# A change to a kernel

A Trainium2 kernel in Tile for eight cores. Each change is traced through the code before it is run; then its result is given, and at the end why.

## The inputs

From the reference program:

~~~python
kernel_name = 'mk_adj_preln_d2_adj_r2_7ee320'
~~~

The reference program's inputs, by name, type and shape, before any split over the cores:

~~~text
x: bfloat16 [8192, 128]
adj: bfloat16 [8192, 8192]
L0_gnn_W: bfloat16 [128, 128]
L0_gnn_b: bfloat16 [128]
L1_gnn_gcn_w: bfloat16 [128, 128]
L1_gnn_gcn_b: bfloat16 [128]
L1_gnn_ln_g: bfloat16 [128]
L1_gnn_ln_b: bfloat16 [128]
L1_gnn_w_in: bfloat16 [128, 512]
L1_gnn_conv_w: bfloat16 [256, 4]
L1_gnn_conv_b: bfloat16 [256]
L1_gnn_w_xp: bfloat16 [256, 40]
L1_gnn_w_dt: bfloat16 [8, 256]
L1_gnn_b_dt: bfloat16 [256]
L1_gnn_A_log: bfloat16 [256, 16]
L1_gnn_D_skip: bfloat16 [256]
L1_gnn_w_out: bfloat16 [256, 128]
~~~

## The kernel

This version passes the check below. Parts that the changes do not touch are left out, as marked.

~~~python
from collections import deque
import numpy as np
import concourse.bass as bass
import concourse.tile as tile
from concourse import mybir
from concourse.masks import make_identity
BF = mybir.dt.bfloat16
F32 = mybir.dt.float32
AF = mybir.ActivationFunctionType
ALU = mybir.AluOpType
PSUM = bass.MemoryType.PSUM
def input_shard_spec():
    return {}
def kernel(tc, ins, outs):
    nc = tc.nc
    V, S, G, T = nc.vector, nc.scalar, nc.gpsimd, nc.tensor
    x, adj, out = ins["x"], ins["adj"], outs[0]
    W0, b0 = ins["L0_gnn_W"], ins["L0_gnn_b"]
    gcn_w, gcn_b = ins["L1_gnn_gcn_w"], ins["L1_gnn_gcn_b"]
    ln_g, ln_b = ins["L1_gnn_ln_g"], ins["L1_gnn_ln_b"]
    w_in, conv_w, conv_b = ins["L1_gnn_w_in"], ins["L1_gnn_conv_w"], ins["L1_gnn_conv_b"]
    w_xp, w_dt, b_dt = ins["L1_gnn_w_xp"], ins["L1_gnn_w_dt"], ins["L1_gnn_b_dt"]
# ... lines 23 to 27 left out
    NW = len(waves)
    wof = {b: (w, j) for w, bl in enumerate(waves) for j, b in enumerate(bl)}
    NB = [len(bl) for bl in waves]
    rv = [nc.dram_tensor(f"rv{b}", [4, 16, 8, 128], BF, kind="Internal") for b in range(8)]
    bcr = [nc.dram_tensor(f"bcr{b}", [32, 8, 128], BF, kind="Internal") for b in range(8)]
    oall = [nc.dram_tensor(f"oall{b}", [8, 128, 128], BF, kind="Internal") for b in range(8)]
    mask_c = nc.inline_tensor(np.array([[0.0]] + [[1.0]] * 7, np.float32))
    per = tc.alloc_tile_pool(name="per", bufs=1)
    big = tc.alloc_tile_pool(name="big", bufs=1)
    BB = 64 * 128 * 2
    adjT = [big.tile([128, 64, NB[w] * 128], BF, name=f"adjT{w}", offset=waves[w][0] * BB) for w in range(NW)]
    haloT = per.tile([128, 64, 24], BF, name="haloT")
    h2all = per.tile([128, 8, 1024], BF, name="h2all")
    x1 = per.tile([128, 8, 128], F32, name="x1")
    ident = per.tile([128, 128], BF, name="ident")
    identf = per.tile([128, 128], F32, name="identf")
    yr = [per.tile([128, 2, 128], BF, name=f"yr{b}") for b in range(8)]
    drecv = [y[0:8, :, :].rearrange("p h t -> p (h t)").bitcast(F32) for y in yr]
    epsc = per.tile([128, 2], F32, name="epsc")
    WT = per.tile([128, 128], BF, name="WT")
    gw = per.tile([128, 128], BF, name="gw")
    b0bc = per.tile([128, 128], BF, name="b0bc")
    Wk = per.tile([128, 4, 256], BF, name="Wk")
    wz = per.tile([128, 256], BF, name="wz")
    wbc = per.tile([128, 2, 32], BF, name="wbc")
    wo = per.tile([128, 2, 128], BF, name="wo")
    vec = per.tile([128, 15], F32, name="vec")
    vb = per.tile([128, 9], BF, name="vb")
    Asc = per.tile([128, 4], F32, name="Asc")
    mask = per.tile([128, 1], F32, name="mask")
    selY = per.tile([128, 32], BF, name="selY")
    Cm = per.tile([128, 128], BF, name="Cm")
    J1 = per.tile([128, 128], BF, name="J1")
    dinv_own = per.tile([128, 8], F32, name="dinv_own")
    dinv = per.tile([128, 8, 8], F32, name="dinv")
    rr = per.tile([128, 8], F32, name="rr")
    h3h = per.tile([128, 24], BF, name="h3h")
    W2 = per.tile([128, 2, 256], BF, name="W2")
    mb = per.tile([128, 1], F32, name="mb")
    SO = 7 * BB
    wnat = big.tile([128, 128], BF, name="wnat", offset=SO)
    wxc = big.tile([128, 256], BF, name="wxc", offset=SO + 256)
    cwb = big.tile([128, 1024], BF, name="cwb", offset=SO + 768)
    wxp = big.tile([128, 2, 40], BF, name="wxp", offset=SO + 3072)
    wdt = big.tile([8, 256], BF, name="wdt", offset=SO + 3328)
    wxT = big.tile([8, 2, 128], BF, name="wxT", offset=SO + 3840)
    av = big.tile([128, 4], BF, name="av", offset=SO + 2816)
    ae = big.tile([128, 4], F32, name="ae", offset=SO + 2848)
    gb, gv, bv = vec[:, 0:1], vec[:, 1:2], vec[:, 2:3]
    cb, ncb, zb, nzb, bdt, Dk = vec[:, 3:5], vec[:, 5:7], vec[:, 7:9], vec[:, 9:11], vec[:, 11:13], vec[:, 13:15]
    hp = tc.alloc_tile_pool(name="hp", bufs=1)
    hall = hp.tile([128, 8, 1024], BF, name="hall")
    xo = hp.tile([128, 8, 128], BF, name="xo")
    h0 = hp.tile([128, 8, 128], BF, name="h0")
    shared = [hall[:], h2all[:]] + [y[:] for y in yr]
    shared += [t[:, :, :, :] for t in rv] + [t[:, :, :] for t in bcr] + [t[:, :, :] for t in oall]
    with tc.collective(replica_groups=[list(range(8))], shared_outs=shared, sems=16 + 4 * 8) as cc, tc.manual_schedule():
        sems = list(cc.sems)
        make_identity(nc, ident[:])
        make_identity(nc, identf[:])
# ... lines 88 to 90 left out
        G.tensor_tensor(Cm[:], ident[:], J1[:], op=ALU.subtract)
        idv = ident[:].rearrange("p (g d) -> p g d", g=4)
        G.tensor_add(selY[:], idv[:, 0, :], idv[:, 1, :])
        G.tensor_add(selY[:], selY[:], idv[:, 2, :])
        G.tensor_add(selY[:], selY[:], idv[:, 3, :])
        with tc.tile_pool(name="warm", bufs=1, space=PSUM) as wps:
            wt_ = wps.tile([128, 128], BF, name="wt_")
            for _ in range(40):
                T.transpose(wt_[:], ident[:], ident[:])
        def rstd(dst, src, eps):
            S.activation(dst, src, AF.Ln, bias=epsc[:, 0:1] if eps == 1e-5 else epsc[:, 1:2])
            S.activation(dst, dst, AF.Exp, scale=-0.5)
        lp = tc.alloc_tile_pool(name="ln0", bufs=1)
        xv = x[:, :].rearrange("(b c p) m -> c p b m", c=8, p=128)
        st0 = lp.tile([128, 8, 6], F32, name="st0")
        mv0 = lp.tile([128, 8, 2], F32, name="mv0")
# ... lines 107 to 117 left out
        def send_h0(p):
            sl = slice(p * 256, p * 256 + 256)
            sm_ = sems[0] if p == 0 else sems[12 + p]
            inc = cc.remote_dma_broadcast_einops(hall[:, :, sl], h0[:, 2 * p:2 * p + 2, :].rearrange("p b f -> p (b f)"),
                                                 remote_sem=sm_, repeat="R p c -> S p R c")
            cc.wait_inc(sm_, inc, acquire=[hall[:, :, sl]])
        Av = A_log[:, :].rearrange("(h s p) (g i) -> s h g p i", h=2, s=8, g=4)
        small = deque([
# ... lines 126 to 144 left out
        def load_small():
            if small:
                o, i = small.popleft()
                nc.sync.dma_start(out=o, in_=i)
        def setup_t(ps):
            T.transpose(ps[:, 0:64].bitcast(BF), wnat[:], ident[:])
            for h in range(2):
                T.transpose(ps[0:8, 64 + h * 64:128 + h * 64].bitcast(BF), wxp[:, h, 0:8], ident[:])
            V.tensor_copy(WT[:], ps[:, 0:64].bitcast(BF))
            V.tensor_copy(wxT[:].rearrange("p h c -> p (h c)"), ps[0:8, 64:192].bitcast(BF))
        def setup_wk(k):
            cwv = cwb[:].rearrange("p (c k) -> p k c", k=4)
            G.tensor_tensor(Wk[:, k, :], wxc[:], cwv[:, k, :], op=ALU.mult)
        def setup_wbc():
            for h in range(2):
                for w in range(2):
                    G.tensor_copy(wbc[:, h, :].rearrange("p (g w i) -> p w g i", g=4, w=2)[:, w, :, :],
                                  wxp[:, h, 8 + 16 * w:24 + 16 * w].rearrange("p (g i) -> p g i", g=4))
        def setup_w2(ps):
            for h in range(2):
                T.matmul(ps[:, h * 256:h * 256 + 256], lhsT=wxT[:, h, :], rhs=wdt[:], start=True, stop=True)
            V.tensor_copy(W2[:].rearrange("p h c -> p (h c)"), ps[:])
        def setup_vec():
            V.tensor_copy(vec[:, 0:3], vb[:, 0:3])
            V.tensor_copy(bdt, vb[:, 7:9])
            S.activation(ae[:], av[:], AF.Exp)
            V.tensor_scalar(Asc[:], ae[:], -1.0, 0.0, op0=ALU.mult, op1=ALU.add)
            V.tensor_scalar(mb[:], mask[:], -1.0, bv, op0=ALU.add, op1=ALU.mult)
        def setup_bias(ps):
            lb = vb[:, 2:3]
            for h in range(2):
# ... lines 176 to 185 left out
        acc0 = tc.alloc_tile_pool(name="acc0", bufs=1, space=PSUM)
        a0A = acc0.tile([128, 4, 128], F32, name="a0A")
        a0B = acc0.tile([128, 2, 128], F32, name="a0B")
        a0C = acc0.tile([128, 2, 128], F32, name="a0C")
        a0 = [a0A[:, 0:2, :], a0A[:, 2:4, :], a0B[:], a0C[:]]
        npool = tc.alloc_tile_pool(name="nat", bufs=5)
        sm = tc.alloc_tile_pool(name="sm", bufs=2)
        tps = tc.alloc_tile_pool(name="tp", bufs=2, space=PSUM)
        dps = tc.alloc_tile_pool(name="dps", bufs=1, space=PSUM)
        def hblk(c, b):
            return hall[:, c, b * 128:(b + 1) * 128]
        def arhs(q, b):
            w, j = wof[b]
            return adjT[w][:, q, j * 128:(j + 1) * 128]
        started = set()
        def mm0(s, p):
            bank = (0, 0, 0, 0, 1, 1, 2, 2)[p]
            first = bank not in started
            started.add(bank)
            for c in range(8):
                T.matmul(a0[p // 2][:, p % 2, :], lhsT=hblk(c, s), rhs=arhs(s * 8 + c, p), start=first and c == 0,
                         stop=(s == 7 and c == 7), skip_group_check=True)
        pend = deque()
        def drain(n):
            while pend and n > 0:
                mm0(*pend.popleft())
                n -= 1
        dsums = {}
        def load(b, kc):
            nt = npool.tile([128, 2048], BF, name="nt")
            cs = slice(kc * 2048, kc * 2048 + 2048)
            nc.sync.dma_start(out=nt[:], in_=adv[bass.ds(pid, 1), b, :, cs].rearrange("a p m -> (a p) m"))
            return nt
        hnat = big.tile([24, 8192], BF, name="hnat", offset=6 * BB)
        def load_halo():
            nc.sync.dma_start(out=hnat[0:3, :], in_=adh[bass.ds((pid + 63) % 64, 1), 125:128, :].rearrange("a p m -> (a p) m"))
            nc.sync.dma_start(out=hnat[3:24, :], in_=adh[bass.ds(pid + 7, 7, step=8), 125:128, :])
        jkA = h2all[:, 0:2, :].rearrange("p c f -> p (c f)")
        jkD = h2all[:, 2:4, :].rearrange("p c f -> p (c f)")
        def degree(b, kc, nt):
            if kc == 0:
                dsums[b] = sm.tile([128, 5], F32, name="dp")
# ... lines 228 to 238 left out
        def transp(b, kc, nt):
            pt = tps.tile([128, 16, 128], BF, name="pt")
            pts[b, kc] = pt
            rows = 128 if b < 8 else 24
            for c in range(16):
                o = c * 128 + (kc * 2048 if b == 8 else 0)
                T.transpose(pt[:, c, 0:rows], nt[0:rows, o:o + 128], ident[0:rows, 0:rows])
        def evac(b, kc):
            pt = pts.pop((b, kc))
            qs = slice(kc * 16, kc * 16 + 16)
            if b < 8:
                w, j = wof[b]
                V.tensor_copy(adjT[w][:, qs, j * 128:(j + 1) * 128], pt[:])
            else:
                V.tensor_copy(haloT[:, qs, :], pt[:, :, 0:24])
        def sum_d(b):
            dsum = sm.tile([128, 1], F32, name="dsum")
# ... lines 256 to 258 left out
            rss[b] = sm.tile([128, 1], F32, name="rs")
# ... lines 260 to 262 left out
        rss = {}
        def prescale(lo, hi):
            sb = sqd[:, lo:hi].unsqueeze(2).to_broadcast([128, hi - lo, 128])
            G.tensor_tensor(x1[:, lo:hi, :], xo[:, lo:hi, :], sb, op=ALU.mult)
            G.tensor_tensor(Bb[:, lo:hi, :], b0bc[:].unsqueeze(1).to_broadcast([128, hi - lo, 128]), sb, op=ALU.mult)
        sqd = lp.tile([128, 8], F32, name="sqd")
        epd = lp.tile([128, 8], F32, name="epd")
        Bb = lp.tile([128, 8, 128], BF, name="Bb")
        drt = {}
        def send_pe(b):
            drt[b] = dps.tile([128, 512], F32, name="dr")
            T.matmul(drt[b][0:1, 0:128], lhsT=rss[b][:], rhs=identf[:], start=True, stop=True)
        def send_d(b):
            dsend = sm.tile([1, 128], F32, name="dsend")
            V.tensor_copy(dsend[:], drt.pop(b)[0:1, 0:128])
            inc = cc.remote_dma_broadcast_einops(drecv[b], dsend[:], remote_sem=sems[1 + b],
                                                 repeat="R p c -> S (R p) c")
            cc.wait_inc(sems[1 + b], inc, acquire=[drecv[b]])
        def recv_pe(b):
            drt[b] = dps.tile([128, 512], F32, name="dr")
            T.transpose(drt[b][:, 128:136], drecv[b], identf[0:8, 0:8])
        def recv_d(b):
            V.tensor_copy(dinv[:, b, :], drt.pop(b)[:, 128:136])
            if b == 7:
                for c in range(8):
                    V.tensor_scalar(hblk(c, b), hblk(c, b), dinv[:, b, c:c + 1], 0.0, op0=ALU.mult, op1=ALU.add)
            else:
                hb = hall[:, :, b * 128:(b + 1) * 128]
                G.tensor_tensor(hb, hb, dinv[:, b, :].unsqueeze(2).to_broadcast([128, 8, 128]), op=ALU.mult)
        known, loaded = [], []
        def know(b):
            known.append(b)
            for p in loaded:
                pend.append((b, p))
        def have(b):
            loaded.append(b)
            for k in known:
                pend.append((k, b))
# ... lines 301 to 303 left out
        def load_upto(n):
            nonlocal nload
            while nload < min(n, 32):
                nts[order[nload]] = load(*order[nload])
                nload += 1
# ... lines 309 to 314 left out
        for t, (b, kc) in enumerate(order):
# ... lines 316 to 351 left out
            if t == 11:
                setup_t(dps.tile([128, 512], F32, name="dr"))
# ... lines 354 to 357 left out
            if t == 15:
                setup_w2(dps.tile([128, 512], F32, name="dr"))
            if t == 23:
                setup_bias(dps.tile([128, 512], F32, name="dr"))
# ... lines 362 to 365 left out
        def by_p():
            rest = sorted(pend, key=lambda sp: sp[1])
            pend.clear()
            pend.extend(rest)
# ... lines 370 to 384 left out
        st = lp.tile([128, 8, 6], F32, name="st1")
        mv = lp.tile([128, 8, 2], F32, name="mv1")
        h2 = h0
        s0 = lp.tile([128, 8, 128], BF, name="s0")
        def epi(p):
            bs = (2 * p, 2 * p + 1)
            po = tps.tile([128, 2, 128], F32, name="po", tag="pt")
# ... lines 392 to 409 left out
            inc = cc.remote_dma_broadcast_einops(h2all[:, :, sl], h2[:, pr, :].rearrange("p b f -> p (b f)"),
                                                 remote_sem=sems[9 + p], repeat="R p c -> S p R c")
            cc.wait_inc(sems[9 + p], inc, acquire=[h2all[:, :, sl]])
        drain(len([1 for sp in pend if sp[1] < 4]))
        for b in range(4):
# ... lines 415 to 435 left out
        fr = tc.alloc_tile_pool(name="fr", bufs=1, reuse_waits="tile")
        keep = tc.alloc_tile_pool(name="keep", bufs=1, reuse_waits="tile")
        sc = tc.alloc_tile_pool(name="sc", bufs=2, reuse_waits="tile")
        ps = tc.alloc_tile_pool(name="ps1", bufs=1, space=PSUM, reuse_waits="tile")
        uD, sz = {}, {}
        l1q, a1s = deque(), {}
        def l1_start(w):
            n = NB[w] * 128
            a1s[w] = ps.tile([128, 256], F32, name="a1")
            def one(q):
                b, c = q // 8, q % 8
                T.matmul(a1s[w][:, 0:n], lhsT=h2all[:, c, b * 128:(b + 1) * 128], rhs=adjT[w][:, q, :],
                         start=(q == 0), stop=(q == 63))
            for q in range(64):
                l1q.append((one, q))
        def l1fill(k):
            while k > 0 and l1q:
                f, q = l1q.popleft()
                f(q)
                k -= 1
        def front(w):
            bl, nb_ = waves[w], NB[w]
            n = nb_ * 128
            m = n + 24 if w == 0 else n
            fills = ([5, 6, 24, 24, 64] if w == 0 else [4, 4, 14, 14, 28]) if w < 2 else [0] * 5
            if w == 0:
                l1_start(0)
                a1h = ps.tile([128, 256], F32, name="a1h", tag="HX")
                for q in range(64):
                    b, c = q // 8, q % 8
                    l1fill(1)
                    T.matmul(a1h[:, 0:24], lhsT=h2all[:, c, b * 128:(b + 1) * 128], rhs=haloT[:, q, :],
                             start=(q == 0), stop=(q == 63))
            l1fill(100)
            a1 = a1s[w]
            s1 = fr.tile([128, 256], BF, name="s1")
            S.activation(s1[:, 0:n], a1[:, 0:n], AF.Copy)
            if w == 0:
                S.activation(s1[:, n:m], a1h[:, 0:24], AF.Copy)
            if w + 1 < NW:
                l1_start(w + 1)
            hps = ps.tile([128, 256], F32, name="hps", tag="HX")
            T.matmul(hps[:, 0:m], lhsT=gw[:], rhs=s1[:, 0:m], start=True, stop=True)
            l1fill(fills[0])
            hr = fr.tile([128, 256], BF, name="hr")
            S.activation(hr[:, 0:m], hps[:, 0:m], AF.Relu, bias=gb)
            yield
            cv = ps.tile([128, 2, 256], F32, name="cv", tag="HC")
            cen, var = cv[:, 0, :], cv[:, 1, :]
            T.matmul(cen[:, 0:m], lhsT=Cm[:], rhs=hr[:, 0:m], start=True, stop=True, skip_group_check=True)
            l1fill(fills[1])
            sq = fr.tile([128, 256], BF, name="sq")
            S.activation(sq[:, 0:m], cen[:, 0:m], AF.Square)
            yield
            T.matmul(var[:, 0:m], lhsT=J1[:], rhs=sq[:, 0:m], start=True, stop=True, skip_group_check=True)
            l1fill(fills[2])
            rs = fr.tile([128, 256], F32, name="rs")
            rstd(rs[:, 0:m], var[:, 0:m], 1e-5)
            yield
            h3 = fr.tile([128, 2, 131], BF, name="h3")
            if w == 0:
                V.scalar_tensor_tensor(h3h[:], cen[:, n:m], gv, rs[:, n:m], op0=ALU.mult, op1=ALU.mult)
            V.scalar_tensor_tensor(h3[:, 0:nb_, 3:131], cen[:, 0:n].rearrange("p (j t) -> p j t", t=128), gv,
                                   rs[:, 0:n].rearrange("p (j t) -> p j t", t=128), op0=ALU.mult, op1=ALU.mult)
            if w == 0:
                V.tensor_scalar(h3h[:, 0:3], h3h[:, 0:3], mask[:, 0:1], mb[:, 0:1], op0=ALU.mult, op1=ALU.add)
            V.tensor_copy(h3[:, 0:nb_, 0:3], h3h[:, bl[0] * 3:bl[0] * 3 + nb_ * 3].rearrange("p (j r) -> p j r", r=3))
            xc = ps.tile([128, 2, 2, 128], F32, name="xc")
            zp = ps.tile([128, 2, 2, 128], F32, name="zp")
            for h in range(2):
                for j in range(nb_):
                    for tap in range(4):
                        T.matmul(xc[:, h, j, :], lhsT=Wk[:, tap, h * 128:(h + 1) * 128], rhs=h3[:, j, tap:tap + 128],
                                 start=(tap == 0), stop=(tap == 3))
            for h in range(2):
                T.matmul(zp[:, h, 0:nb_, :], lhsT=wz[:, h * 128:(h + 1) * 128], rhs=h3[:, 0:nb_, 3:131], start=True, stop=True)
            l1fill(fills[3])
            yield
            e1 = fr.tile([128, 2, 2, 128], F32, name="e1")
            e1v = e1[:, :, 0:nb_, :]
            for h in range(2):
                S.activation(e1[:, h, 0:nb_, :], xc[:, h, 0:nb_, :], AF.Exp, scale=-1.0, bias=ncb[:, h:h + 1])
            S.activation(e1v, e1v, AF.Ln, bias=1.0)
            S.activation(e1v, e1v, AF.Exp, scale=-1.0)
            yield
            u = fr.tile([128, 2, 2, 128], BF, name="u")
            for h in range(2):
                V.scalar_tensor_tensor(u[:, h, 0:nb_, :], xc[:, h, 0:nb_, :], cb[:, h:h + 1], e1[:, h, 0:nb_, :],
                                       op0=ALU.add, op1=ALU.mult)
            dbc = ps.tile([32, 256], F32, name="dbc", tag="HX")
            for h in range(2):
                T.matmul(dbc[:, 0:n], lhsT=wbc[:, h, :], rhs=u[:, h, 0:nb_, :], start=(h == 0), stop=(h == 1))
            dtp = ps.tile([128, 2, 256], F32, name="dtp", tag="D")
            for j in range(2):
                for h in range(2):
                    T.matmul(dtp[:, j, 0:n], lhsT=W2[:, h, j * 128:(j + 1) * 128], rhs=u[:, h, 0:nb_, :], start=(h == 0), stop=(h == 1))
            l1fill(fills[4])
            yield
            bcs = fr.tile([32, 2, 128], BF, name="bcs")
            S.activation(bcs[:, 0:nb_, :], dbc[:, 0:n].rearrange("p (j t) -> p j t", t=128), AF.Copy)
            for j, b in enumerate(bl):
                sm_ = sems[17 + 4 * b]
                inc = cc.remote_dma_broadcast_einops(bcr[b][:, :, :], bcs[:, j, :], remote_sem=sm_, repeat="R p t -> S p R t")
                cc.wait_inc(sm_, inc, acquire=[bcr[b][:, :, :]])
            ab = fr.tile([128, 2, 256], F32, name="ab")
            rl = fr.tile([128, 2, 256], F32, name="rl", tag="e1")
            for h in range(2):
                S.activation(ab[:, h, 0:n], dtp[:, h, 0:n], AF.Abs, bias=bdt[:, h:h + 1])
            S.activation(ab[:, :, 0:n], ab[:, :, 0:n], AF.Exp, scale=-1.0)
            S.activation(ab[:, :, 0:n], ab[:, :, 0:n], AF.Ln, bias=1.0)
            if w > 0:
                for h in range(2):
                    S.activation(rl[:, h, 0:n], dtp[:, h, 0:n], AF.Relu, bias=bdt[:, h:h + 1])
            yield
            for h in range(2 if w == 0 else 0):
                V.tensor_scalar(rl[:, h, 0:n], dtp[:, h, 0:n], bdt[:, h:h + 1], 0.0, op0=ALU.add, op1=ALU.max)
            dtw = fr.tile([128, 4, 2, 128], BF, name="dtw")
            V.tensor_tensor(dtw[:, 0:2, 0:nb_, :], ab[:, :, 0:n].rearrange("p h (j t) -> p h j t", t=128),
                            rl[:, :, 0:n].rearrange("p h (j t) -> p h j t", t=128), op=ALU.add)
            V.tensor_tensor(dtw[:, 2:4, 0:nb_, :], dtw[:, 0:2, 0:nb_, :], u[:, :, 0:nb_, :], op=ALU.mult)
            for j, b in enumerate(bl):
                sm_ = sems[16 + 4 * b]
                inc = cc.remote_dma_broadcast_einops(rv[b][:, :, :, :], dtw[:, :, j, :], remote_sem=sm_,
                                                     rearrange="R (S p) q t -> S q p R t", sizes=dict(p=16))
                cc.wait_inc(sm_, inc, acquire=[rv[b][:, :, :, :]])
            yield
            e2 = fr.tile([128, 2, 2, 128], F32, name="e2", tag="e1")
            e2v = e2[:, :, 0:nb_, :]
            for h in range(2):
                S.activation(e2[:, h, 0:nb_, :], zp[:, h, 0:nb_, :], AF.Exp, scale=-1.0, bias=nzb[:, h:h + 1])
            S.activation(e2v, e2v, AF.Ln, bias=1.0)
            S.activation(e2v, e2v, AF.Exp, scale=-1.0)
            uD[w] = keep.tile([128, 2, nb_, 128], BF, name=f"uD{w}")
            for h in range(2):
                S.activation(uD[w][:, h, :, :], u[:, h, 0:nb_, :], AF.Copy, scale=Dk[:, h:h + 1])
            yield
            sz[w] = keep.tile([128, 2, nb_, 128], BF, name=f"sz{w}")
            for h in range(2):
                V.scalar_tensor_tensor(sz[w][:, h, :, :], zp[:, h, 0:nb_, :], zb[:, h:h + 1], e2[:, h, 0:nb_, :],
                                       op0=ALU.add, op1=ALU.mult)
            yield
        hst, blk, ats, hcs, bbs, yps, ysbs, ops, obs = {}, {}, {}, {}, {}, {}, {}, {}, {}
        for b in range(8):
            blk[b] = [None, None, None]
        def scan_load_dt(b):
            rvv = rv[b][:, :, :, :].rearrange("(x h) p r t -> (h p) x (r t)", x=2)
            dwt = sc.tile([128, 2, 1024], BF, name="dwt")
            for g in range(4):
                nc.sync.dma_start(out=dwt[g * 32:g * 32 + 32, :, :], in_=rvv)
            blk[b][0] = dwt
        def scan_load_bc(b, wq):
            bcv = bcr[b][:, :, :].rearrange("(g w i) r t -> g w i (r t)", w=2, g=4)
            BC = big.tile([128, 4, 1024], BF, name=f"BC{b}{wq}", offset=(b % 2) * 2 * BB + wq * 8192)
            for g in range(4):
                nc.sync.dma_start(out=BC[g * 32:g * 32 + 32, :, :],
                                  in_=bcv[g, wq].unsqueeze(0).to_broadcast([32, 4, 1024]))
            blk[b][1 + wq] = BC
        def step_exp(n):
            b, i = n // 4, n % 4
            ats[n] = big.tile([128, 1024], F32, name=f"a{n}", offset=BB + (n % 3) * 4096)
            S.activation(ats[n][:], blk[b][0][:, 0, :], AF.Exp, scale=Asc[:, i:i + 1])
        POOLBB = (1, 4, 6)
        def on_pool(n):
            return n >= 4 and n % 8 in POOLBB
        def step_bb(n):
            b, i = n // 4, n % 4
            if on_pool(n):
                bbs[n] = big.tile([128, 1024], BF, name=f"bb{n}", offset=BB + 12288 + (n % 8 == 4) * 2048)
            else:
                bbs[n] = sc.tile([128, 1024], BF, name="bb", bufs=1)
            (G if on_pool(n) else V).tensor_tensor(bbs[n][:], blk[b][0][:, 1, :], blk[b][1][:, i, :], op=ALU.mult)
        def step_scan(n):
            b, i = n // 4, n % 4
            if b % 2 == 0:
                h_ = sc.tile([128, 1024], BF, name=f"h{i}", bufs=1)
            else:
                h_ = big.tile([128, 1024], BF, name=f"hb{n}", offset=3 * BB + i * 2048)
            init = 0.0 if b == 0 else hst[n - 4][:, 1023:1024]
            V.tensor_tensor_scan(h_[:], ats[n][:], bbs[n][:], init, op0=ALU.mult, op1=ALU.add)
            hst[n] = h_
        def step_hc(n):
            b, i = n // 4, n % 4
            if n % 4 < 2:
                hcs[n] = big.tile([128, 1024], BF, name=f"hc{n}", offset=3 * BB + 12288 + (n % 4) * 2048)
            else:
                hcs[n] = sc.tile([128, 1024], BF, name="hc", bufs=2)
            G.tensor_tensor(hcs[n][:], hst[n][:], blk[b][2][:, i, :], op=ALU.mult)
        def step_y(n):
            b, i = n // 4, n % 4
            if i == 0:
                yps[b] = ps.tile([32, 2, 512], F32, name="yp")
            for q in range(2):
                T.matmul(yps[b][:, q, :], lhsT=selY[:], rhs=hcs[n][:, q * 512:(q + 1) * 512], start=(i == 0), stop=(i == 3))
        def y_out(b):
            ysb = big.tile([32, 8, 128], BF, name=f"ysb{b}", offset=3 * BB + 8192 + (b % 2) * 2048)
            S.activation(ysb[:].rearrange("p r t -> p (r t)"), yps[b][:].rearrange("p q t -> p (q t)"), AF.Copy)
            sm_ = sems[18 + 4 * b]
            inc = cc.remote_dma_broadcast_einops(yr[b][:], ysb[:], remote_sem=sm_,
                                                 rearrange="R (h p) S t -> S (R p) h t", sizes=dict(h=2))
            cc.wait_inc(sm_, inc, acquire=[yr[b][:]])
        def tail_a(b):
            w, j = wof[b]
            gt = fr.tile([128, 2, 128], BF, name="gt")
            V.tensor_tensor(gt[:], yr[b][:], uD[w][:, :, j, :], op=ALU.add)
            V.tensor_tensor(gt[:], gt[:], sz[w][:, :, j, :], op=ALU.mult)
            ops[b] = ps.tile([128, 128], F32, name="op", tag="HX")
            for h in range(2):
                T.matmul(ops[b][:], lhsT=gt[:, h, :], rhs=wo[:, h, :], start=(h == 0), stop=(h == 1))
        def tail_b(b):
            ob = fr.tile([128, 128], BF, name="ob")
            V.tensor_tensor(ob[:], ops[b][:], x1[:, b, :], op=ALU.add)
            sm_ = sems[19 + 4 * b]
            inc = cc.remote_dma_broadcast_einops(oall[b][:, :, :], ob[:], remote_sem=sm_, repeat="R p f -> S R p f")
            cc.wait_inc(sm_, inc, acquire=[oall[b][:, :, :]])
        def store(b):
            nc.sync.dma_start(out=out[b * 1024:(b + 1) * 1024, :].rearrange("(p r) f -> p (r f)", p=128),
                              in_=oall[b][:, :, :].rearrange("r p c -> (r p c)").rearrange("(q z) -> q z", q=128))
        fronts = [front(w) for w in range(NW)]
        def stages(*ws):
            for w in ws:
                next(fronts[w], None)
        stages(0, 0, 0, 0, 0, 0, 0)
        scan_load_bc(0, 0)
        stages(0)
        scan_load_dt(0)
        scan_load_bc(0, 1)
        stages(1, 1, 1, 0, 1, 0, 1)
        step_exp(0)
        step_exp(1)
        todo = {0: (1, 1, 2), 1: (1, 2, 2), 2: (1, 2), 3: (1, 2), 4: (2, 2), 5: (2,), 6: (2,), 7: (2,)}
        for w_, n_ in ((3, 5), (4, 13)):
            for k in range(10):
                todo[n_ + k] = todo.get(n_ + k, ()) + (w_,)
        LY = 3
        for n in range(32):
# ... lines 671 to 687 left out
            stages(*todo.get(n, ()))
# ... lines 689 to 711 left out
~~~

## The check

Each version is built for the chip and then run in the instruction-level simulator with its race detector on. The run must end, and the outputs must be finite and agree with the reference within bounds. A version can fail by a data race, a semaphore race, a deadlock, NaN or inf, wrong values, a read of memory that it has not written, or a refusal by the build. The simulator fills memory that was never written with NaN and refuses most reads of bytes that still belong to an earlier tile. Tile gives a tile its slot at its first write; tiles of one tag take their slots in the order in which the code first writes them, while other ready work may be reordered; a deadlock over slots is found when the kernel is built.

## Change 1, to the kernel above

~~~diff
--- before.py
+++ after.py
@@ -41,8 +41,11 @@
     x1 = per.tile([128, 8, 128], F32, name="x1")
     ident = per.tile([128, 128], BF, name="ident")
     identf = per.tile([128, 128], F32, name="identf")
-    yr = [per.tile([128, 2, 128], BF, name=f"yr{b}") for b in range(8)]
-    drecv = [y[0:8, :, :].rearrange("p h t -> p (h t)").bitcast(F32) for y in yr]
+    yrall = per.tile([128, 9, 2, 128], BF, name="yrall")
+    yr = [yrall[:, b, :, :] for b in range(8)]
+    drecv = [yrall[0:8, b, :, :].rearrange("p h t -> p (h t)").bitcast(F32) for b in range(8)]
+    dtr = yrall[0:32, 1:9, :, :].rearrange("p (x b) h t -> p x (b h) t", x=2)
+    selR = per.tile([32, 128], BF, name="selR")
     epsc = per.tile([128, 2], F32, name="epsc")
     WT = per.tile([128, 128], BF, name="WT")
     gw = per.tile([128, 128], BF, name="gw")
@@ -79,9 +82,9 @@
     hall = hp.tile([128, 8, 1024], BF, name="hall")
     xo = hp.tile([128, 8, 128], BF, name="xo")
     h0 = hp.tile([128, 8, 128], BF, name="h0")
-    shared = [hall[:], h2all[:]] + [y[:] for y in yr]
+    shared = [hall[:], h2all[:], yrall[:]]
     shared += [t[:, :, :, :] for t in rv] + [t[:, :, :] for t in bcr] + [t[:, :, :] for t in oall]
-    with tc.collective(replica_groups=[list(range(8))], shared_outs=shared, sems=16 + 4 * 8) as cc, tc.manual_schedule():
+    with tc.collective(replica_groups=[list(range(8))], shared_outs=shared, sems=16 + 4 * 8 + 1) as cc, tc.manual_schedule():
         sems = list(cc.sems)
         make_identity(nc, ident[:])
         make_identity(nc, identf[:])
@@ -90,6 +93,7 @@
         V.memset(J1[:], 1.0 / 128)
         G.tensor_tensor(Cm[:], ident[:], J1[:], op=ALU.subtract)
         idv = ident[:].rearrange("p (g d) -> p g d", g=4)
+        G.tensor_copy(selR[:].rearrange("p (g d) -> p g d", g=4), idv[0:32, 0, :].unsqueeze(1).to_broadcast([32, 4, 32]))
         G.tensor_add(selY[:], idv[:, 0, :], idv[:, 1, :])
         G.tensor_add(selY[:], selY[:], idv[:, 2, :])
         G.tensor_add(selY[:], selY[:], idv[:, 3, :])
@@ -273,7 +277,7 @@
             drt[b] = dps.tile([128, 512], F32, name="dr")
             T.matmul(drt[b][0:1, 0:128], lhsT=rss[b][:], rhs=identf[:], start=True, stop=True)
         def send_d(b):
-            dsend = sm.tile([1, 128], F32, name="dsend")
+            dsend = sm.tile([1, 128], F32, name="dsend", bufs=1)
             V.tensor_copy(dsend[:], drt.pop(b)[0:1, 0:128])
             inc = cc.remote_dma_broadcast_einops(drecv[b], dsend[:], remote_sem=sems[1 + b],
                                                  repeat="R p c -> S (R p) c")
@@ -438,142 +442,198 @@
         sc = tc.alloc_tile_pool(name="sc", bufs=2, reuse_waits="tile")
         ps = tc.alloc_tile_pool(name="ps1", bufs=1, space=PSUM, reuse_waits="tile")
         uD, sz = {}, {}
-        l1q, a1s = deque(), {}
-        def l1_start(w):
+        l1q = deque()
+        a1 = ps.tile([128, 2, 256], F32, name="a1")
+        def l1_queue(w):
             n = NB[w] * 128
-            a1s[w] = ps.tile([128, 256], F32, name="a1")
             def one(q):
                 b, c = q // 8, q % 8
-                T.matmul(a1s[w][:, 0:n], lhsT=h2all[:, c, b * 128:(b + 1) * 128], rhs=adjT[w][:, q, :],
-                         start=(q == 0), stop=(q == 63))
+                T.matmul(a1[:, w % 2, 0:n], lhsT=h2all[:, c, b * 128:(b + 1) * 128], rhs=adjT[w][:, q, :],
+                         start=(q == 0), stop=(q == 63), skip_group_check=True)
             for q in range(64):
-                l1q.append((one, q))
+                l1q.append((w, one, q))
         def l1fill(k):
             while k > 0 and l1q:
-                f, q = l1q.popleft()
+                _, f, q = l1q.popleft()
                 f(q)
                 k -= 1
-        def front(w):
+        def l1flush(w):
+            while l1q and l1q[0][0] <= w:
+                l1fill(1)
+        first = {}
+        def tiles(w):
+            if w == 1:
+                return first
+            big_ = 280 if w == 0 else 256
+            d = dict(
+                s1=fr.tile([128, 280], BF, name="s1"), hr=fr.tile([128, 280], BF, name="hr"),
+                sq=fr.tile([128, 280], BF, name="sq"), rs=fr.tile([128, 280], F32, name="rs"),
+                h3=fr.tile([128, 2, 131], BF, name="h3", bufs=2), dtw=fr.tile([128, 4, 2, 128], BF, name="dtw"),
+                bcs=fr.tile([32, 2, 128], BF, name="bcs"), ab=fr.tile([128, 2, 256], F32, name="ab"),
+                rl=fr.tile([128, 2, 256], F32, name="rl"), u=fr.tile([128, 2, 2, 128], BF, name="u", bufs=2))
+            if w == 0:
+                first.update(d)
+                return first
+            return d
+        def front(w, fills=(0, 0, 0, 0)):
             bl, nb_ = waves[w], NB[w]
             n = nb_ * 128
             m = n + 24 if w == 0 else n
-            fills = ([5, 6, 24, 24, 64] if w == 0 else [4, 4, 14, 14, 28]) if w < 2 else [0] * 5
+            co = 152 if w == 1 else 0
+            j0 = 1 if w == 1 else 0
+            js = slice(j0, j0 + nb_)
+            ms = slice(co, co + m)
+            ns = slice(co, co + n)
+            ds_ = slice(j0 * 128, j0 * 128 + n)
+            d = tiles(w)
+            s1, hr, sq, rs, h3, u, bcs, ab, rl, dtw = (d[k] for k in ("s1", "hr", "sq", "rs", "h3", "u", "bcs", "ab", "rl", "dtw"))
             if w == 0:
-                l1_start(0)
-                a1h = ps.tile([128, 256], F32, name="a1h", tag="HX")
+                d["HX"] = ps.tile([128, 512], F32, name="HX")
+                a1h = d["HX"][:, 0:24]
                 for q in range(64):
                     b, c = q // 8, q % 8
                     l1fill(1)
-                    T.matmul(a1h[:, 0:24], lhsT=h2all[:, c, b * 128:(b + 1) * 128], rhs=haloT[:, q, :],
-                             start=(q == 0), stop=(q == 63))
-            l1fill(100)
-            a1 = a1s[w]
-            s1 = fr.tile([128, 256], BF, name="s1")
-            S.activation(s1[:, 0:n], a1[:, 0:n], AF.Copy)
+                    T.matmul(a1h, lhsT=h2all[:, c, b * 128:(b + 1) * 128], rhs=haloT[:, q, :],
+                             start=(q == 0), stop=(q == 63), skip_group_check=True)
+                for k in range(1, NW):
+                    l1_queue(k)
+            l1flush(w)
+            S.activation(s1[:, ns], a1[:, w % 2, 0:n], AF.Copy)
             if w == 0:
-                S.activation(s1[:, n:m], a1h[:, 0:24], AF.Copy)
-            if w + 1 < NW:
-                l1_start(w + 1)
-            hps = ps.tile([128, 256], F32, name="hps", tag="HX")
-            T.matmul(hps[:, 0:m], lhsT=gw[:], rhs=s1[:, 0:m], start=True, stop=True)
+                S.activation(s1[:, n:m], a1h, AF.Copy)
+            if w < 2:
+                hps = d["HX"][:, 24 + co:24 + co + m]
+            else:
+                hps = ps.tile([128, 512], F32, name="HX")[:, 0:m]
             l1fill(fills[0])
-            hr = fr.tile([128, 256], BF, name="hr")
-            S.activation(hr[:, 0:m], hps[:, 0:m], AF.Relu, bias=gb)
-            yield
-            cv = ps.tile([128, 2, 256], F32, name="cv", tag="HC")
-            cen, var = cv[:, 0, :], cv[:, 1, :]
-            T.matmul(cen[:, 0:m], lhsT=Cm[:], rhs=hr[:, 0:m], start=True, stop=True, skip_group_check=True)
+            T.matmul(hps, lhsT=gw[:], rhs=s1[:, ms], start=True, stop=True, skip_group_check=True)
+            yield
+            S.activation(hr[:, ms], hps, AF.Relu, bias=gb)
+            if w != 1:
+                d["HC"] = ps.tile([128, 512], F32, name="HC")
+            co_, vo = ((0, 152), (304, 0), (0, 256))[min(w, 2)]
+            cen, var = d["HC"][:, co_:co_ + m], d["HC"][:, vo:vo + m]
             l1fill(fills[1])
-            sq = fr.tile([128, 256], BF, name="sq")
-            S.activation(sq[:, 0:m], cen[:, 0:m], AF.Square)
-            yield
-            T.matmul(var[:, 0:m], lhsT=J1[:], rhs=sq[:, 0:m], start=True, stop=True, skip_group_check=True)
+            T.matmul(cen, lhsT=Cm[:], rhs=hr[:, ms], start=True, stop=True, skip_group_check=True)
+            yield
+            S.activation(sq[:, ms], cen, AF.Square)
             l1fill(fills[2])
-            rs = fr.tile([128, 256], F32, name="rs")
-            rstd(rs[:, 0:m], var[:, 0:m], 1e-5)
-            yield
-            h3 = fr.tile([128, 2, 131], BF, name="h3")
+            T.matmul(var, lhsT=J1[:], rhs=sq[:, ms], start=True, stop=True, skip_group_check=True)
+            yield
+            rstd(rs[:, ms], var, 1e-5)
+            yield
             if w == 0:
                 V.scalar_tensor_tensor(h3h[:], cen[:, n:m], gv, rs[:, n:m], op0=ALU.mult, op1=ALU.mult)
-            V.scalar_tensor_tensor(h3[:, 0:nb_, 3:131], cen[:, 0:n].rearrange("p (j t) -> p j t", t=128), gv,
-                                   rs[:, 0:n].rearrange("p (j t) -> p j t", t=128), op0=ALU.mult, op1=ALU.mult)
+            V.scalar_tensor_tensor(h3[:, js, 3:131], cen[:, 0:n].rearrange("p (j t) -> p j t", t=128), gv,
+                                   rs[:, ns].rearrange("p (j t) -> p j t", t=128), op0=ALU.mult, op1=ALU.mult)
             if w == 0:
                 V.tensor_scalar(h3h[:, 0:3], h3h[:, 0:3], mask[:, 0:1], mb[:, 0:1], op0=ALU.mult, op1=ALU.add)
-            V.tensor_copy(h3[:, 0:nb_, 0:3], h3h[:, bl[0] * 3:bl[0] * 3 + nb_ * 3].rearrange("p (j r) -> p j r", r=3))
-            xc = ps.tile([128, 2, 2, 128], F32, name="xc")
-            zp = ps.tile([128, 2, 2, 128], F32, name="zp")
-            for h in range(2):
-                for j in range(nb_):
+            V.tensor_copy(h3[:, js, 0:3], h3h[:, bl[0] * 3:bl[0] * 3 + nb_ * 3].rearrange("p (j r) -> p j r", r=3))
+            if w != 1:
+                d["xc"] = ps.tile([128, 2, 2, 128], F32, name="xc")
+            xc = d["xc"]
+            l1fill(fills[3])
+            for h in range(2):
+                for j in range(j0, j0 + nb_):
                     for tap in range(4):
                         T.matmul(xc[:, h, j, :], lhsT=Wk[:, tap, h * 128:(h + 1) * 128], rhs=h3[:, j, tap:tap + 128],
-                                 start=(tap == 0), stop=(tap == 3))
-            for h in range(2):
-                T.matmul(zp[:, h, 0:nb_, :], lhsT=wz[:, h * 128:(h + 1) * 128], rhs=h3[:, 0:nb_, 3:131], start=True, stop=True)
-            l1fill(fills[3])
-            yield
-            e1 = fr.tile([128, 2, 2, 128], F32, name="e1")
-            e1v = e1[:, :, 0:nb_, :]
-            for h in range(2):
-                S.activation(e1[:, h, 0:nb_, :], xc[:, h, 0:nb_, :], AF.Exp, scale=-1.0, bias=ncb[:, h:h + 1])
+                                 start=(tap == 0), stop=(tap == 3), skip_group_check=True)
+            yield
+            if w != 1:
+                d["e1"] = fr.tile([128, 2, 2, 128], F32, name="e1")
+            e1 = d["e1"]
+            e1v = e1[:, :, js, :]
+            for h in range(2):
+                S.activation(e1[:, h, js, :], xc[:, h, js, :], AF.Exp, scale=-1.0, bias=ncb[:, h:h + 1])
             S.activation(e1v, e1v, AF.Ln, bias=1.0)
             S.activation(e1v, e1v, AF.Exp, scale=-1.0)
             yield
-            u = fr.tile([128, 2, 2, 128], BF, name="u")
-            for h in range(2):
-                V.scalar_tensor_tensor(u[:, h, 0:nb_, :], xc[:, h, 0:nb_, :], cb[:, h:h + 1], e1[:, h, 0:nb_, :],
+            for h in range(2):
+                V.scalar_tensor_tensor(u[:, h, js, :], xc[:, h, js, :], cb[:, h:h + 1], e1[:, h, js, :],
                                        op0=ALU.add, op1=ALU.mult)
-            dbc = ps.tile([32, 256], F32, name="dbc", tag="HX")
-            for h in range(2):
-                T.matmul(dbc[:, 0:n], lhsT=wbc[:, h, :], rhs=u[:, h, 0:nb_, :], start=(h == 0), stop=(h == 1))
-            dtp = ps.tile([128, 2, 256], F32, name="dtp", tag="D")
+            if w < 2:
+                do = (304, 0)[w]
+                dbc = d["HX"][0:32, do:do + n]
+            else:
+                dbc = ps.tile([128, 512], F32, name="dbc", tag="HX")[0:32, 0:n]
+            for h in range(2):
+                T.matmul(dbc, lhsT=wbc[:, h, :], rhs=u[:, h, js, :], start=(h == 0), stop=(h == 1), skip_group_check=True)
+            if w != 1:
+                d["D"] = ps.tile([128, 2, 256], F32, name="D")
+            dtp = d["D"]
             for j in range(2):
                 for h in range(2):
-                    T.matmul(dtp[:, j, 0:n], lhsT=W2[:, h, j * 128:(j + 1) * 128], rhs=u[:, h, 0:nb_, :], start=(h == 0), stop=(h == 1))
-            l1fill(fills[4])
-            yield
-            bcs = fr.tile([32, 2, 128], BF, name="bcs")
-            S.activation(bcs[:, 0:nb_, :], dbc[:, 0:n].rearrange("p (j t) -> p j t", t=128), AF.Copy)
+                    T.matmul(dtp[:, j, ds_], lhsT=W2[:, h, j * 128:(j + 1) * 128], rhs=u[:, h, js, :],
+                             start=(h == 0), stop=(h == 1), skip_group_check=True)
+            yield
+            if w == 0:
+                V.tensor_copy(bcs[:, js, :], dbc.rearrange("p (j t) -> p j t", t=128))
+            else:
+                S.activation(bcs[:, js, :], dbc.rearrange("p (j t) -> p j t", t=128), AF.Copy)
             for j, b in enumerate(bl):
                 sm_ = sems[17 + 4 * b]
-                inc = cc.remote_dma_broadcast_einops(bcr[b][:, :, :], bcs[:, j, :], remote_sem=sm_, repeat="R p t -> S p R t")
+                inc = cc.remote_dma_broadcast_einops(bcr[b][:, :, :], bcs[:, j0 + j, :], remote_sem=sm_, repeat="R p t -> S p R t")
                 cc.wait_inc(sm_, inc, acquire=[bcr[b][:, :, :]])
-            ab = fr.tile([128, 2, 256], F32, name="ab")
-            rl = fr.tile([128, 2, 256], F32, name="rl", tag="e1")
-            for h in range(2):
-                S.activation(ab[:, h, 0:n], dtp[:, h, 0:n], AF.Abs, bias=bdt[:, h:h + 1])
-            S.activation(ab[:, :, 0:n], ab[:, :, 0:n], AF.Exp, scale=-1.0)
-            S.activation(ab[:, :, 0:n], ab[:, :, 0:n], AF.Ln, bias=1.0)
-            if w > 0:
-                for h in range(2):
-                    S.activation(rl[:, h, 0:n], dtp[:, h, 0:n], AF.Relu, bias=bdt[:, h:h + 1])
-            yield
-            for h in range(2 if w == 0 else 0):
-                V.tensor_scalar(rl[:, h, 0:n], dtp[:, h, 0:n], bdt[:, h:h + 1], 0.0, op0=ALU.add, op1=ALU.max)
-            dtw = fr.tile([128, 4, 2, 128], BF, name="dtw")
-            V.tensor_tensor(dtw[:, 0:2, 0:nb_, :], ab[:, :, 0:n].rearrange("p h (j t) -> p h j t", t=128),
-                            rl[:, :, 0:n].rearrange("p h (j t) -> p h j t", t=128), op=ALU.add)
-            V.tensor_tensor(dtw[:, 2:4, 0:nb_, :], dtw[:, 0:2, 0:nb_, :], u[:, :, 0:nb_, :], op=ALU.mult)
-            for j, b in enumerate(bl):
+            for h in range(2):
+                S.activation(ab[:, h, ds_], dtp[:, h, ds_], AF.Abs, bias=bdt[:, h:h + 1])
+            S.activation(ab[:, :, ds_], ab[:, :, ds_], AF.Exp, scale=-1.0)
+            S.activation(ab[:, :, ds_], ab[:, :, ds_], AF.Ln, bias=1.0)
+            for h in range(2):
+                if w == 0:
+                    V.tensor_scalar(rl[:, h, ds_], dtp[:, h, ds_], bdt[:, h:h + 1], 0.0, op0=ALU.add, op1=ALU.max)
+                else:
+                    S.activation(rl[:, h, ds_], dtp[:, h, ds_], AF.Relu, bias=bdt[:, h:h + 1])
+            yield
+            V.tensor_tensor(dtw[:, 0:2, js, :], ab[:, :, ds_].rearrange("p h (j t) -> p h j t", t=128),
+                            rl[:, :, ds_].rearrange("p h (j t) -> p h j t", t=128), op=ALU.add)
+            if w == 0:
+                send_first(dtw, 0)
+            V.tensor_tensor(dtw[:, 2:4, js, :], dtw[:, 0:2, js, :], u[:, :, js, :], op=ALU.mult)
+            if w == 0:
+                send_first(dtw, 1)
+            for j, b in enumerate(bl if w else ()):
                 sm_ = sems[16 + 4 * b]
-                inc = cc.remote_dma_broadcast_einops(rv[b][:, :, :, :], dtw[:, :, j, :], remote_sem=sm_,
+                inc = cc.remote_dma_broadcast_einops(rv[b][:, :, :, :], dtw[:, :, j0 + j, :], remote_sem=sm_,
                                                      rearrange="R (S p) q t -> S q p R t", sizes=dict(p=16))
                 cc.wait_inc(sm_, inc, acquire=[rv[b][:, :, :, :]])
             yield
+            zp = ps.tile([128, 2, 2, 128], F32, name="zp")
+            for h in range(2):
+                T.matmul(zp[:, h, :, :], lhsT=wz[:, h * 128:(h + 1) * 128], rhs=h3[:, :, 3:131], start=True, stop=True)
             e2 = fr.tile([128, 2, 2, 128], F32, name="e2", tag="e1")
-            e2v = e2[:, :, 0:nb_, :]
-            for h in range(2):
-                S.activation(e2[:, h, 0:nb_, :], zp[:, h, 0:nb_, :], AF.Exp, scale=-1.0, bias=nzb[:, h:h + 1])
-            S.activation(e2v, e2v, AF.Ln, bias=1.0)
-            S.activation(e2v, e2v, AF.Exp, scale=-1.0)
-            uD[w] = keep.tile([128, 2, nb_, 128], BF, name=f"uD{w}")
-            for h in range(2):
-                S.activation(uD[w][:, h, :, :], u[:, h, 0:nb_, :], AF.Copy, scale=Dk[:, h:h + 1])
-            yield
-            sz[w] = keep.tile([128, 2, nb_, 128], BF, name=f"sz{w}")
-            for h in range(2):
-                V.scalar_tensor_tensor(sz[w][:, h, :, :], zp[:, h, 0:nb_, :], zb[:, h:h + 1], e2[:, h, 0:nb_, :],
+            for h in range(2):
+                S.activation(e2[:, h, :, :], zp[:, h, :, :], AF.Exp, scale=-1.0, bias=nzb[:, h:h + 1])
+            S.activation(e2[:], e2[:], AF.Ln, bias=1.0)
+            S.activation(e2[:], e2[:], AF.Exp, scale=-1.0)
+            k = bl[0] // 2
+            uD[k] = keep.tile([128, 2, 2, 128], BF, name=f"uD{k}")
+            for h in range(2):
+                S.activation(uD[k][:, h, :, :], u[:, h, :, :], AF.Copy, scale=Dk[:, h:h + 1])
+            yield
+            sz[k] = keep.tile([128, 2, 2, 128], BF, name=f"sz{k}")
+            for h in range(2):
+                V.scalar_tensor_tensor(sz[k][:, h, :, :], zp[:, h, :, :], zb[:, h:h + 1], e2[:, h, :, :],
                                        op0=ALU.add, op1=ALU.mult)
             yield
+        def send_first(dtw, x_):
+            sm_ = sems[16 if x_ == 0 else 48]
+            inc = cc.remote_dma_broadcast_einops(dtr[:, x_, :, :], dtw[:, 2 * x_:2 * x_ + 2, 0, :], remote_sem=sm_,
+                                                 rearrange="R (S p) h t -> S (h p) R t", sizes=dict(p=16))
+            cc.wait_inc(sm_, inc, acquire=[dtr[:, x_, :, :]])
+        def spread_first():
+            dt0 = ps.tile([128, 2, 512], F32, name="dt0", tag="yp")
+            for q in range(2):
+                T.matmul(dt0[:, q, :], lhsT=selR[:], rhs=dtr[:, 0, q * 4:q * 4 + 4, :], start=True, stop=True)
+            xq = [ps.tile([128, 512], F32, name="xq", tag=t_) for t_ in ("zp", "HC")]
+            for q in range(2):
+                T.matmul(xq[q][:], lhsT=selR[:], rhs=dtr[:, 1, q * 4:q * 4 + 4, :], start=True, stop=True)
+            return dt0, xq
+        def keep_first(dt0, xq):
+            dwt = sc.tile([128, 2, 1024], BF, name="dwt")
+            V.tensor_copy(dwt[:, 1, 0:512], xq[0][:])
+            V.tensor_copy(dwt[:, 1, 512:1024], xq[1][:])
+            blk[0][0] = dwt
+            blk[0].append(dt0)
         hst, blk, ats, hcs, bbs, yps, ysbs, ops, obs = {}, {}, {}, {}, {}, {}, {}, {}, {}
         for b in range(8):
             blk[b] = [None, None, None]
@@ -583,17 +643,19 @@
             for g in range(4):
                 nc.sync.dma_start(out=dwt[g * 32:g * 32 + 32, :, :], in_=rvv)
             blk[b][0] = dwt
-        def scan_load_bc(b, wq):
+        def scan_load_bc(b, wq, lo=0, hi=4, eng=None):
             bcv = bcr[b][:, :, :].rearrange("(g w i) r t -> g w i (r t)", w=2, g=4)
-            BC = big.tile([128, 4, 1024], BF, name=f"BC{b}{wq}", offset=(b % 2) * 2 * BB + wq * 8192)
+            if lo == 0:
+                blk[b][1 + wq] = big.tile([128, 4, 1024], BF, name=f"BC{b}{wq}", offset=(b % 2) * 2 * BB + wq * 8192)
+            BC = blk[b][1 + wq]
             for g in range(4):
-                nc.sync.dma_start(out=BC[g * 32:g * 32 + 32, :, :],
-                                  in_=bcv[g, wq].unsqueeze(0).to_broadcast([32, 4, 1024]))
-            blk[b][1 + wq] = BC
+                (eng or nc.sync).dma_start(out=BC[g * 32:g * 32 + 32, lo:hi, :],
+                                           in_=bcv[g, wq, lo:hi].unsqueeze(0).to_broadcast([32, hi - lo, 1024]))
         def step_exp(n):
             b, i = n // 4, n % 4
             ats[n] = big.tile([128, 1024], F32, name=f"a{n}", offset=BB + (n % 3) * 4096)
-            S.activation(ats[n][:], blk[b][0][:, 0, :], AF.Exp, scale=Asc[:, i:i + 1])
+            src = blk[b][0][:, 0, :] if b else blk[b][3][:].rearrange("p q t -> p (q t)")
+            S.activation(ats[n][:], src, AF.Exp, scale=Asc[:, i:i + 1])
         POOLBB = (1, 4, 6)
         def on_pool(n):
             return n >= 4 and n % 8 in POOLBB
@@ -630,13 +692,13 @@
             ysb = big.tile([32, 8, 128], BF, name=f"ysb{b}", offset=3 * BB + 8192 + (b % 2) * 2048)
             S.activation(ysb[:].rearrange("p r t -> p (r t)"), yps[b][:].rearrange("p q t -> p (q t)"), AF.Copy)
             sm_ = sems[18 + 4 * b]
-            inc = cc.remote_dma_broadcast_einops(yr[b][:], ysb[:], remote_sem=sm_,
+            inc = cc.remote_dma_broadcast_einops(yr[b], ysb[:], remote_sem=sm_,
                                                  rearrange="R (h p) S t -> S (R p) h t", sizes=dict(h=2))
-            cc.wait_inc(sm_, inc, acquire=[yr[b][:]])
+            cc.wait_inc(sm_, inc, acquire=[yr[b]])
         def tail_a(b):
-            w, j = wof[b]
+            w, j = b // 2, b % 2
             gt = fr.tile([128, 2, 128], BF, name="gt")
-            V.tensor_tensor(gt[:], yr[b][:], uD[w][:, :, j, :], op=ALU.add)
+            V.tensor_tensor(gt[:], yr[b], uD[w][:, :, j, :], op=ALU.add)
             V.tensor_tensor(gt[:], gt[:], sz[w][:, :, j, :], op=ALU.mult)
             ops[b] = ps.tile([128, 128], F32, name="op", tag="HX")
             for h in range(2):
@@ -650,22 +712,38 @@
         def store(b):
             nc.sync.dma_start(out=out[b * 1024:(b + 1) * 1024, :].rearrange("(p r) f -> p (r f)", p=128),
                               in_=oall[b][:, :, :].rearrange("r p c -> (r p c)").rearrange("(q z) -> q z", q=128))
-        fronts = [front(w) for w in range(NW)]
-        def stages(*ws):
-            for w in ws:
+        fills = {0: (20, 14, 14, 16), 1: (0, 10, 0, 16)}
+        l1_queue(0)
+        fronts = [front(w, fills.get(w, (0, 0, 0, 0))) for w in range(NW)]
+        SN = {}
+        def go(w, seq):
+            for ch in seq:
                 next(fronts[w], None)
-        stages(0, 0, 0, 0, 0, 0, 0)
-        scan_load_bc(0, 0)
-        stages(0)
-        scan_load_dt(0)
-        scan_load_bc(0, 1)
-        stages(1, 1, 1, 0, 1, 0, 1)
+                SN[w] = SN.get(w, "") + ch
+        go(0, "ABCDE")
+        go(1, "A")
+        go(0, "F")
+        go(1, "B")
+        go(0, "G")
+        go(1, "C")
+        go(0, "H")
+        scan_load_bc(0, 0, 0, 2)
+        go(1, "D")
+        go(0, "I")
+        go(1, "EF")
+        scan_load_bc(0, 0, 2, 4, nc.scalar)
+        scan_load_bc(0, 1, 0, 4, nc.scalar)
+        l1fill(16)
+        go(1, "G")
+        first_ = spread_first()
+        keep_first(*first_)
         step_exp(0)
+        go(1, "H")
         step_exp(1)
-        todo = {0: (1, 1, 2), 1: (1, 2, 2), 2: (1, 2), 3: (1, 2), 4: (2, 2), 5: (2,), 6: (2,), 7: (2,)}
-        for w_, n_ in ((3, 5), (4, 13)):
-            for k in range(10):
-                todo[n_ + k] = todo.get(n_ + k, ()) + (w_,)
+        go(2, "A")
+        todo = {0: ("1I", "2B", "2C", "2D"), 1: ("2E", "2F"), 2: ("2G", "2H"), 3: ("2I",), 4: ("1J",), 5: ("1K", "2J"), 6: ("2K", "3A"),
+                7: ("3B", "3C", "3D"), 8: ("3E", "3F"), 9: ("3G", "3H"), 10: ("3I",), 11: ("3J",), 12: ("3K",),
+                13: ("4A",), 14: ("4B", "4C", "4D"), 15: ("4E", "4F"), 16: ("4G", "4H"), 17: ("4I",), 18: ("4J",), 19: ("4K",)}
         LY = 3
         for n in range(32):
             b, i = n // 4, n % 4
@@ -685,7 +763,8 @@
                 step_bb(n)
             step_scan(n)
             l1fill(13)
-            stages(*todo.get(n, ()))
+            for st_ in todo.get(n, ()):
+                go(int(st_[0]), st_[1])
             if i == 2 and b >= 1:
                 y_out(b - 1)
             if i == 1 and b < 7:
~~~

### Trace

1. The diff, hunk by hunk.
 - `yr` becomes slices of `yrall` [128,9,2,128]. `drecv` and the new `dtr` are views of it, and `selR` [32,128] is new.
 - `shared` holds `yrall[:]`, and there is one more semaphore (49).
 - `selR` is filled on GpSimd from `idv`.
 - `dsend` gets `bufs=1`.
 - `front` is rewritten. Waves 0 and 1 share tiles, `a1` is one bank split in halves, and HX, HC, xc and D are carved by column.
 - `scan_load_bc` loads in parts, and `step_exp` reads PSUM for block 0.
 - `y_out` and `tail_a` are reindexed, and a new stage order is given.

2. Views. `dtr` takes slots 1 to 8 of partitions 0 to 31: x=0 is slots 1–4, x=1 is slots 5–8. (b h) merges to 8×128, the [32,2,8,128] that is needed. `selR` is four copies of a 32×32 identity, so `lhsT=selR[:]` with K=32 replicates row k to k, k+32, k+64 and k+96. The old `dwt` loads made the same layout with `(h p) x (r t)`. Values pass through fp32 PSUM unchanged.

3. Can a peer's `dtr` write meet an unread `drecv`? The peer's wave 0 needs `h2all` from this core. This core's `h2` needs the layer-0 sums, and those need `recv_d` for every block. The degree reads therefore come first.

4. Can a peer's `yr[1]` (slot 1) overwrite `dtr` while PE still reads it? The peer's `y_out(1)` needs scan 1, which needs `rv[1]` from all cores. This core sends `rv[1]` in "1I" at n=0, from a `dtw` that VectorE writes after `keep_first`. Those copies wait for the `xq` matmuls, which PE issues after the `dt0` ones; the Trainium skill's tensor page says MATMULs complete in program order. Slot 0, used by `yr[0]`, is outside `dtr`. Ordered.

5. Does the `send_first` pattern address properly? `"R (S p) h t -> S (h p) R t"` puts h on destination partitions while the source keeps it in the free dimension. The skill's DMA page warns of a later dimension that steps partitions. The existing `y_out` has the mirror case: `"R (h p) S t -> S (R p) h t"` has (h p) on source partitions. How the helper emits this is not printed. The shapes agree (32, 8, 128), but a residual risk stays.

6. Semaphores. `sems[16]` served `rv[0]`, and `for j, b in enumerate(bl if w else ())` drops that use, so x=0 has it alone. `sems[48]` is the last of 49, since 19+4·7=47. No two increments share a wait.

7. PSUM banks: a1, HX, HC, xc, D and zp take one each, yp two; 8 of 8. `dt0` [128,2,512] fits yp's two banks.

8. `a1` accumulation. Does the start of wave 1 clear wave 0's bits too early? The queue is FIFO, and the halo loop calls `l1fill(1)` 64 times, so wave 0 ends first. Cleared bits leave data alone. Wave 1's 64 matmuls come from 20+14+14+16 in 0A, 0B, 0C and 0E, all before "1A". Wave 2 then writes half 0, after 0A read it, and gets 10+16+16=42 before "2A" flushes the rest. Wave 3 uses half 1 only after that. The last, wave 4, uses half 0 after 2A's read.

9. Carved columns. HX: a1h 0–24, hps 24–176, wave 1 hps 176–304, wave 0 dbc 304–432, wave 1 dbc 0–128; the last lands on columns whose readers, 0A and 0B, are past. HC: wave 1 var 0–128 overwrites wave 0 cen, whose last read is 0E, and "1C" comes after that. D and xc use separate j halves, and no foreign start falls between the matmuls of one group. Same-bank accesses of two engines are serialized by Tile.

10. Tag order.
 - HX: wave 2's hps at "2A" follows "1H", the last dbc read.
 - HC: `xq` comes after 1E and is drained by `keep_first`; 2B follows.
 - zp: `xq` precedes 1J.
 - yp: `dt0` is read by `step_exp(0..3)`, while `step_y` runs three trips late (`LY = 3`). The loop lines that call them are left out.
 - e1: first, 2F (n=1), read in 2G (n=2), e2 in 1J (n=4), read in 1K (n=5) before 2J, 2K (n=6), 3F (n=8).
 - h3 and u, two slots: wave 3 needs the first one back at n=8 and n=9, and 1J at n=4 is its last use.
 - dtw: 2I at n=3 follows 1I.
 - Is HX now held over a trip? 3A (n=6) to 3B (n=7) and 4A (n=13) to 4B (n=14). `tail_a` uses HX also, and its call sites are left out, so this cannot be settled. 3B's read waits only on 3A.

11. SBUF bytes, tiles rounded to 32. big 131072; per 35360 with the 768 new bytes; sum 166432. First phase: hp 20480, visible lp 4672, nat 20480, sm about 704 with one `dsend`; 212768 against about 208 KiB. Unseen lp tiles could matter, and the total is 256 above the passing one. Later phase: fr is 3·576+1120+1088+2048+512+2048+2048+2048+2048+512+256=15456, keep 8192, sc 22528; 46176 of about 46400 free, assuming the earlier pools are released. It fits on the visible lines, narrowly.

12. First reads. `zp` reads all of h3: j=0 from wave 0, j=1 from wave 1. `uD[0]` reads both u halves at 1J, after 1G. `dwt[:,0,:]` of block 0 is never written, but `step_exp` takes `blk[b][3]` for b=0 and `step_bb` reads only `[:, 1, :]`. `BC` is created when lo is 0, and parts 0:2 and 2:4 cover it. Wave 0 never runs J or K, and nothing needs `uD` by wave: `tail_a` uses b//2, and k=bl[0]//2 gives 0 to 3.

13. Overlays in `big`. BC for block 0 sits on adjT0, last read in wave 0; `ats` sits on adjT1, whose matmuls end by 0E; `hc` and `hb` sit on adjT2, finished at 2A before the loop. No unread bytes are lost.

14. Cross-core waiting. `spread_first` needs every peer's 0I, which each core issues before its own spread. ScalarE's BC loads need only 0H sends. No cycle appears. `dsend` with one slot waits only for its own send.

15. Weighing. No fault follows from the printed lines. The riskiest new access is `dtr` reused under `yr`; it is closed by the chain from `keep_first` through "1I" to `rv[1]`. Space, HX against the unseen `tail_a` calls, and the split-partition destination remain as lesser risks. A pass is forecast.

Verdict before the run: it passes the check (chance of passing: 70 in 100).

### Result

The version passed the check.

## Why change 1 passed

A near version deadlocked:

~~~text
concourse.bass_interp.DeadlockException: Deadlock detected!
Tile h3_2268 (needed by I-2350, InstTensorScalarPtr from kernel.py::527) is waiting for a slot of tag 'h3' (without tag= or offset=, a tile's tag is its name) of pool 'fr' (bufs=1); all of that tag's slots are held by h3_1904.
If the tiles on a line above must be live at the same time, raise bufs= for their tag or give some of them another tag.
Core 0, ins I-2351, InstTensorCopy from kernel.py::531 deadlocked waiting for instruction I-2350, InstTensorScalarPtr from kernel.py::527 to start in instruction I-2351
[cut]
~~~

From that version to this one:

~~~diff
--- before.py
+++ after.py
@@ -469,5 +469,5 @@
                 s1=fr.tile([128, 280], BF, name="s1"), hr=fr.tile([128, 280], BF, name="hr"),
                 sq=fr.tile([128, 280], BF, name="sq"), rs=fr.tile([128, 280], F32, name="rs"),
-                h3=fr.tile([128, 2, 131], BF, name="h3"), dtw=fr.tile([128, 4, 2, 128], BF, name="dtw"),
+                h3=fr.tile([128, 2, 131], BF, name="h3", bufs=2), dtw=fr.tile([128, 4, 2, 128], BF, name="dtw"),
                 bcs=fr.tile([32, 2, 128], BF, name="bcs"), ab=fr.tile([128, 2, 256], F32, name="ab"),
                 rl=fr.tile([128, 2, 256], F32, name="rl"), u=fr.tile([128, 2, 2, 128], BF, name="u", bufs=2))
~~~

The place most likely to break is the life of `h3`. The change moves the `zp` matmuls, which read `rhs=h3[:, :, 3:131]`, out of the stage that writes `h3` into stage J. Waves 0 and 1 share one tile (`first`), so its last readers come in "1J" at n=4. Wave 2's first write to its own `h3` comes in "2E" at n=1.

With `bufs=2` wave 2 takes the second slot. Wave 3 reuses the first at n=8, after "1J". Wave 4 reuses the second at n=15, after "2J" at n=5. `u` is also last read in "1J", after wave 2's first write to its own `u` in "2G" at n=2, and it also has two slots.

The near version lacked only `bufs=2` on `h3`. Its message says `h3_2268`, needed by I-2350, waits while `h3_1904` holds the only slot. Counted from line 469 in the diff above, line 527 is `V.scalar_tensor_tensor(h3[...])` and line 531 is the copy into `h3` after it; wave 2 is the first to need a second `h3` tile. The holder's remaining readers are written later, behind wave 2's `xc` matmuls on TensorE, and those need the new `h3`: a cycle.

In the kernel before the change the `zp` matmuls stood in the stage that wrote `h3`, ahead of the next wave's `h3`, so one slot served. The rule, from the message, is that tiles live at the same time need that many slots under their tag, or some of them another tag.

The trace in hindsight. The forecast was right. Step 10 decided it: "wave 3 needs the first one back at n=8 and n=9, and 1J at n=4 is its last use" matches the code for `h3` and `u`. It left unsaid why two slots are needed at n=1, and the last step ranked `dtr` as riskier.



The space sums recount to 212768 and 46176.

The pass settles, for the build and simulator, three open doubts: unseen `lp` tiles in the space sum, `tail_a` calls against tag HX, and the `S (h p) R t` destination. The space sum and the HX doubt rested on left-out lines, the third on a helper that is not printed. Chip behaviour was not run.

To carry over. When a change moves a tile's last reader to a later stage, find where the next tile of that tag is first written in issue order; if that comes before the moved reader, and the moved reader is queued behind work that needs the new tile, give the tag another slot or one of the tiles another tag.
